# A change to a kernel

A Trainium2 kernel in raw Bass. Each change is traced through the code before it is run; then its result is given, and at the end why.

## The inputs

From the reference program:

~~~python
kernel_name = 'mk_decoder_postln_d1_seqx_r8_f0cf71'
~~~

The reference program's inputs, by name, type and shape:

~~~text
x: float32 [8, 256, 128]
ctx_1024: float32 [8, 256, 128]
mask_BxSxS2_ik1: int32 [8, 256, 256]
L0_attn_Wq: float32 [4, 128, 128]
L0_attn_bq: float32 [4, 128]
L0_attn_Wk: float32 [4, 128, 128]
L0_attn_bk: float32 [4, 128]
L0_attn_Wv: float32 [4, 128, 128]
L0_attn_bv: float32 [4, 128]
L0_attn_Wo: float32 [4, 128, 128]
L0_attn_bo: float32 [4, 128]
L0_attn_ln1_s: float32 [4, 128]
L0_attn_ln1_b: float32 [4, 128]
L0_attn_W1: float32 [4, 128, 512]
L0_attn_b1: float32 [4, 512]
L0_attn_W2: float32 [4, 512, 128]
L0_attn_b2: float32 [4, 128]
L0_attn_ln2_s: float32 [4, 128]
L0_attn_ln2_b: float32 [4, 128]
L0_xattn_w_q: float32 [128, 128]
L0_xattn_b_q: float32 [128]
L0_xattn_w_k: float32 [128, 128]
L0_xattn_b_k: float32 [128]
L0_xattn_w_v: float32 [128, 128]
L0_xattn_b_v: float32 [128]
L0_xattn_w_o: float32 [128, 128]
L0_xattn_b_o: float32 [128]
L0_ffn_positions: int32 [128]
L0_ffn_theta: float32 [32]
L0_ffn_gamma1: float32 [128]
L0_ffn_gamma2: float32 [128]
L0_ffn_q_w: float32 [128, 1024]
L0_ffn_q_b: float32 [1024]
L0_ffn_k_w: float32 [128, 1024]
L0_ffn_k_b: float32 [1024]
L0_ffn_v_w: float32 [128, 1024]
L0_ffn_v_b: float32 [1024]
L0_ffn_o_w: float32 [1024, 128]
L0_ffn_o_b: float32 [128]
L0_ffn_router_w: float32 [128, 31]
L0_ffn_router_b: float32 [31]
L0_ffn_sh_w1: float32 [128, 128]
L0_ffn_sh_b1: float32 [128]
L0_ffn_sh_w2: float32 [128, 128]
L0_ffn_sh_b2: float32 [128]
L0_ffn_re_w1: float32 [31, 128, 128]
L0_ffn_re_b1: float32 [31, 128]
L0_ffn_re_w2: float32 [31, 128, 128]
L0_ffn_re_b2: float32 [31, 128]
~~~

## The kernel

This version passes the check below. Parts that the changes do not touch are left out, as marked.

~~~python
import concourse.bass as bass
from concourse import mybir
from contextlib import ExitStack
B, S, D = 8, 256, 128
NBLK = 4
FF = 512
FC = FF // 128
GT = 512
NG = B * S // GT
TPG = GT // 128
NT = B * S // 128
NROW = 9 + FC
BIAS = {"bq": 0, "bk": 1, "bv": 2, "bo": 3, "b2": 4, "ln1_s": 5, "ln1_b": 6, "ln2_s": 7, "ln2_b": 8, "b1": 9}
XH, XK = 16, 8
BIG = -2.0 ** 100
H, HD = 16, 64
HT = H // 2
HQ = H // 4
E = 31
INV_2PI = 0.15915494309189535
TWO_PI_PARTS = (6.28125, 0.0019350051879882812, 3.0199159819567e-07)
HALF_PI = 1.5707963267948966
PI_BELOW = 3.1415925
def program(nc, t, out):
# ... lines 25 to 28 left out
    ACT = mybir.ActivationFunctionType
    ALU = mybir.AluOpType
    ctx = ExitStack()
    with ctx:
        def sb(name, shape, dt=f32):
            return ctx.enter_context(nc.sbuf_tensor(name, shape, dt))
        AREA = 33 * 1024 + 512
# ... lines 36 to 55 left out
        def shared_r(name, shape):
            at = area_at + 4 * cursor[0]
            shared(shape)
            return nc.alloc_sbuf_tensor_at(name, shape, f32r, offset=at)
        def sem(name):
            return ctx.enter_context(nc.semaphore(name))
        psum = ctx.enter_context(nc.psum_tensor("psum", [128, 8, 512], f32))
        bank = [psum[:, i, :] for i in range(8)]
        ident = sb("ident", [128, 128])
# ... lines 65 to 76 left out
        xT = sb("xT", [128, NG, GT])
# ... lines 78 to 84 left out
        KV = sb("KV", [128, B])
# ... lines 86 to 91 left out
        rT = sb("rT", [128, NG, GT])
# ... lines 93 to 102 left out
        xcol = sb("xcol", [128, 3])
        bqs = sb("bqs", [128, 1])
        cxT = shared([128, GT], at=0)
        maskb = shared([128, TPG, S], bf16)
        qfull = shared([128, GT])
        kfull = shared([128, GT])
        qparts = shared_r("qparts", [128, 2, GT])
        kparts = shared_r("kparts", [128, 2, GT])
        QS = shared_r("QS", [128, 4, GT])
        KS = shared_r("KS", [128, 4, GT])
        negmax = sb("negmax", [128, 4, 2, 2])
        P = shared([128, 4, 2, 2, S])
        PT = shared([128, 2, 2, 512])
# ... lines 116 to 118 left out
        cnrm = shared([128, 4, GT])
        place = shared_r("place", [128, 2, 2, 4 * 128])
        VX = shared([128, TPG, XH, 32], at=27 * 1024)
        ctxk = shared([128, TPG, D])
        maskI = shared([128, TPG, S], i32)
        wx = shared([128, 4, D])
        wxT = shared([128, 4, D])
        wxp = shared([128, 4, 4, 32])
        woP = shared([128, 4, D])
# ... lines 128 to 158 left out
        QR = shared([128, HT, GT])
        KR = shared([128, HT, GT])
# ... lines 161 to 208 left out
        s_r = sem("residual_summed")
# ... lines 210 to 227 left out
        s_mb = sem("mask_ready")
        s_vones = sem("ones_column_set")
        s_xq = sem("cross_q_done")
        s_s0 = sem("cross_first_heads_scored")
        s_qf = sem("cross_q_scaled")
        s_qh = sem("cross_q_high_part")
        s_ql = sem("cross_q_rest")
        s_kh = sem("cross_k_high_part")
        s_kl = sem("cross_k_rest")
        s_plc = sem("placing_matrices_set")
        s_qpl = sem("cross_q_placed")
        s_kpl = sem("cross_k_placed")
        s_qm = sem("cross_q_ready")
        s_ks = sem("cross_k_rows_ready")
        s_ct = sem("context_transposed")
        s_ctc = sem("context_ready")
        s_xk = sem("cross_k_done")
        s_kt = sem("cross_k_ready")
        s_xv = sem("cross_v_done")
        s_vx = sem("cross_v_ready")
        s_s = sem("cross_scores_done")
        s_nm = sem("cross_max_ready")
        s_e = sem("cross_exp_done")
        s_t = sem("cross_probs_transposed")
        s_pt = [sem(f"cross_probs_ready{r}") for r in range(2)]
# ... lines 253 to 257 left out
        s_wo2 = sem("cross_projected")
# ... lines 259 to 310 left out
        CW = 19
        ORDER = [("qkv", 0), ("qkv", 1), ("z", 0), ("qkv", 2), ("z", 1), ("qkv", 3), ("z", 2), ("z", 3),
# ... lines 313 to 317 left out
        PARTS = ((0, 0, 1, 1), (0, 1, 0, 1))
        ACT_COPIES = (1, 3)
        XU = 16
        LNPOS = {("in1", g): g for g in range(4)} | {("in2", g): 4 + g for g in range(4)}
# ... lines 322 to 338 left out
            def block_weight(name, blk):
                w = t["L0_attn_" + name]
                return w[blk] if isinstance(blk, int) else w[bass.ds(blk, 1), :, :].rearrange("a p n -> (a p) n")
            def load_qkv(blk):
                for j, n in enumerate(("Wq", "Wk", "Wv")):
                    sp.dma_start(wqkvo[:, j, :], block_weight(n, blk)).then_inc(s_wqkv, 16)
            def load_o(blk):
                sp.dma_start(wqkvo[:, 3, :], block_weight("Wo", blk)).then_inc(s_wo, 16)
            def load_ff(blk):
                sp.dma_start(w1[:, :], block_weight("W1", blk)).then_inc(s_wff, 16)
                sp.dma_start(w2[:, :, :], block_weight("W2", blk).rearrange("(c p) n -> p c n", p=128)).then_inc(s_wff, 16)
            def load_cross(g):
                sp.dma_start(ctxk[:, :, :], ctxin[:, bass.ds(g * TPG, TPG), :]).then_inc(s_ctx, 16)
            def load_mask(g):
                sp.dma_start(maskI[:, :, :], mskin[:, bass.ds(g * TPG, TPG), :]).then_inc(s_msk, 16)
# ... lines 354 to 406 left out
            def expert(slot, used, w1_src, w2_src, b1_src):
                sp.wait_ge(m_y, used)
                sp.dma_start(we1[:, slot, :], w1_src).then_inc(m_w[slot], 16)
                sp.dma_start(we2[:, slot, :], w2_src).then_inc(m_w[slot], 16)
                sp.dma_start(b1s[:, slot:slot + 1], b1_src).then_inc(m_w[slot], 16)
# ... lines 412 to 451 left out
            def root(g, n, eps):
                pool.wait_ge(s_mv, n + 1)
                pool.tensor_tensor(ve[:, g, :], mv[:, g, :, 1], eps[:, 0:TPG], ALU.add).then_inc(s_ve, 1)
                pool.wait_ge(s_ve, n + 1)
                pool.tensor_tensor(rstd[:, g, :], ve[:, g, :], mhalf[:, 0:TPG], ALU.pow).then_inc(s_rs, 1)
# ... lines 457 to 490 left out
            def rms_root(k):
                pool.wait_ge(s_ss, NT * (k + 1))
                pool.tensor_tensor(ssm[:, k, :], ss[:, k, :], inv_d[:, :], ALU.mult).then_inc(s_rms, 1)
                pool.wait_ge(s_rms, 3 * k + 1)
                pool.tensor_tensor(sse[:, k, :], ssm[:, k, :], eps_o[:, :], ALU.add).then_inc(s_rms, 1)
                pool.wait_ge(s_rms, 3 * k + 2)
                pool.tensor_tensor(rms[:, k, :], sse[:, k, :], mhalf[:, :], ALU.pow).then_inc(s_rms, 1)
# ... lines 498 to 510 left out
        def _(act):
            for g in range(NG):
                act.wait_ge(s_xin, g + 1)
                act.activation(xT[:, g, :], bank[g % 2][:, :], ACT.Copy).then_inc(s_xr, 1)
            with act.Fori(0, NBLK) as blk:
                act.wait_ge(s_bcur, blk + 1)
                for what, g in ORDER:
                    n = NG * blk + g
                    pq, pk = bank[3 * (g % 2)], bank[3 * (g % 2) + 1]
                    if what == "qkv":
# ... lines 521 to 524 left out
                        act.activation(ek[:, g % 2, :], pk[:, :], ACT.Exp, bias=bcur[:, 1:2])
                        act.activation(rk[:, g % 2, :], pk[:, :], ACT.Relu, bias=bcur[:, 1:2]).then_inc(s_ek, 1)
                        act.activation(eq[:, g % 2, :], pq[:, :], ACT.Exp, bias=bcur[:, 0:1])
                        act.activation(rq[:, g % 2, :], pq[:, :], ACT.Relu, bias=bcur[:, 0:1]).then_inc(s_eq, 1)
                    if what == "z":
                        act.wait_ge(s_Q, n + 1)
# ... lines 531 to 537 left out
                    if what == "o":
                        act.wait_ge(s_o, n + 1)
                        act.activation(a1[:, g % 2, :], bank[6 + g % 2][:, :], ACT.Gelu_apprx_tanh,
                                       bias=bcur[:, 3:4]).then_inc(s_a1, 1)
                        act.wait_ge(s_a1, n + 1)
                        if g >= 2:
                            act.wait_ge(s_r, 8 * blk + g - 1)
                        act.activation(a2[:, g % 2, :], a1[:, g % 2, :], ACT.Gelu_apprx_tanh).then_inc(s_a2, 1)
                    if what in ("back1", "back2"):
                        ln = (g if what == "back1" else NG + g)
                        act.wait_ge(s_tb, 8 * blk + ln + 1)
                        if what == "back1":
                            act.activation(x1T[:, g, :], bank[6 + g % 2][:, :], ACT.Identity, bias=bcur[:, 6:7],
                                           scale=bcur[:, 5:6]).then_inc(s_x1, 1)
                        else:
                            act.activation(xT[:, g, :], bank[6 + g % 2][:, :], ACT.Identity, bias=bcur[:, 8:9],
                                           scale=bcur[:, 7:8]).then_inc(s_xr, 1)
                    if what == "ff1":
                        for c in range(FC):
                            act.wait_ge(s_h, FC * n + c + 1)
                            act.activation(hT[:, g % 2, c, :], bank[(FC * g + c) % 3][:, :], ACT.Gelu_apprx_tanh,
                                           bias=bcur[:, 9 + c:10 + c]).then_inc(s_hg, 1)
                    if what == "ff2":
                        act.wait_ge(s_f, n + 1)
                        if g >= 2:
                            act.wait_ge(s_r, 8 * blk + NG + g - 1)
                        act.activation(fT[:, g % 2, :], bank[3][:, :], ACT.Gelu_apprx_tanh, bias=bcur[:, 4:5])\
                            .then_inc(s_fg, 1)
            for g in range(NG):
                act.wait_ge(s_tb, 8 * NBLK + g + 1)
                act.activation(xT[:, g, :], bank[6 + g % 2], ACT.Copy).then_inc(s_xr, 1)
            act.wait_ge(s_bqs, 1)
            with act.Fori(0, NG) as g:
                act.wait_ge(s_xq, g + 1)
                act.activation(qfull[:, :], bank[7], ACT.Identity, bias=bqs[:, 0:1], scale=float(XK) ** -0.5).then_inc(s_qf, 1)
                act.wait_ge(s_qf, g + 1)
                act.activation(qparts[:, 0, :], qfull[:, :], ACT.Copy).then_inc(s_qh, 1)
                for i in range(2):
                    act.wait_ge(s_qpl, 2 * g + i + 1)
                    act.activation(QS[:, 2 * i:2 * i + 2, :], psum[:, 2 * i:2 * i + 2, :], ACT.Copy).then_inc(s_qm, 1)
                def keep(q):
                    act.wait_ge(s_pv, XU * g + 4 * q + 4)
                    act.activation(cnrm[:, :, q * 128:(q + 1) * 128], bank[6 + q % 2].rearrange("p (m n) -> p m n", m=4),
                                   ACT.Copy).then_inc(s_raw, 1)
                for u in range(XU + 2):
                    q, t4 = u // 4, u % 4
                    if u < XU:
# ... lines 585 to 587 left out
                        for r in range(2):
                            for mm in range(2):
                                c = 4 * t4 + 2 * r + mm
                                last = act.activation(P[:, u % 4, r, mm, :], psum[:, 2 * (u % 2) + r, mm * S:(mm + 1) * S],
                                                      ACT.Exp, bias=negmax[:, u % 4, r, mm:mm + 1],
                                                      accum_out=rsum[:, q, c:c + 1])
                        last.then_inc(s_e, 1)
                    v = u - 2
                    if v >= 0 and v % 4 in ACT_COPIES:
                        if v >= 2:
                            act.wait_ge(s_pv, XU * g + v - 1)
                        act.wait_ge(s_t, 2 * (XU * g + v) + 2)
                        act.activation(PT[:, v % 2, 1, :], bank[5], ACT.Copy).then_inc(s_pt[1], 1)
                    if u % 4 == 2 and u > 4:
                        keep(u // 4 - 1)
                keep(TPG - 1)
            for g in range(NG):
                act.wait_ge(s_xnt, g + 1)
                act.activation(xnT[:, g, :], bank[g % 2], ACT.Identity, scale=ccol[:, 0:1]).then_inc(s_xnT, 1)
            for k in range(2):
                act.wait_ge(s_ang, 7 * k + 7)
                act.activation(cs[:, 3 - k, :], rp[:, 0, k, S:2 * S], ACT.Sin).then_inc(s_tab, 1)
            act.wait_ge(s_tab, 2)
            for k in range(2):
                act.activation(cs[:, 1 - k, :], cs[:, 3 - k, :], ACT.Copy, scale=HD ** -0.5).then_inc(s_tab, 1)
            with act.Fori(0, NG) as g:
                def keep(q, th):
                    act.wait_ge(c_pv, XU * g + 4 * q + 2 * th + 2)
                    act.activation(cw[:, 4 * th:4 * th + 4, q * 128:(q + 1) * 128],
                                   bank[6 + th].rearrange("p (m n) -> p m n", m=4), ACT.Copy).then_inc(c_raw, 1)
# ... lines 618 to 634 left out
            for g in range(NG):
                act.wait_ge(s_xnt, NG + g + 1)
                act.activation(anT[:, g, :], bank[g % 2], ACT.Identity, scale=ccol[:, 1:2]).then_inc(s_xnT, 1)
            act.wait_ge(m_st, 3)
            act.activation(lg[:, :, :], lg[:, :, :], ACT.Exp).then_inc(m_ex, 1)
# ... lines 640 to 642 left out
            def gelu(e, e2, g, first):
                k = NG * e + g
                act.wait_ge(m_h, k + 1)
                if not first:
                    act.wait_ge(m_y, k - 1)
                act.activation(hE[:, g % 2, :], bank[g % 2], ACT.Gelu, bias=b1s[:, e2:e2 + 1]).then_inc(m_hg, 1)
            for e in range(2):
                for g in range(NG):
# ... lines 651 to 659 left out
        def _(dve):
# ... lines 661 to 667 left out
            def norm(g, n):
                dve.wait_ge(s_tin, n + 1)
                src = bank[4 + g % 2]
                for i in range(TPG):
                    nc.vector.bn_stats(st[:, g, i, :], src[:, i * D:(i + 1) * D]).then_inc(s_st, 1)
                dve.wait_ge(s_st, TPG * n + TPG)
                nc.vector.memset(hold[:, :], 0.0)
                for i in range(TPG):
                    last = nc.vector.bn_aggr(mv[:, g, i, :], st[:, g, i, :])
                last.then_inc(s_mv, 1)
            def apply(g, n):
                dve.wait_ge(s_rs, n + 1)
                src = bank[4 + g % 2]
                for i in range(TPG):
                    last = nc.vector.tensor_scalar(ntok[:, g, i, :], src[:, i * D:(i + 1) * D], mv[:, g, i, 0:1],
                                                   rstd[:, g, i:i + 1], ALU.subtract, ALU.mult)
                last.then_inc(s_nt, 1)
            with dve.Fori(0, NBLK) as blk:
# ... lines 686 to 689 left out
                for what, g in ORDER:
                    n = NG * blk + g
                    pv = bank[3 * (g % 2) + 2]
                    if what == "qkv":
# ... lines 694 to 703 left out
                        nc.vector.scalar_tensor_tensor(Qt[:, g, :], eq[:, g % 2, :], 1.0, rq[:, g % 2, :],
                                                       ALU.add, ALU.add).then_inc(s_Q, 1)
                        dve.wait_ge(s_K, 2 * n + 2)
                        for h in range(2):
# ... lines 708 to 739 left out
            dve.wait_ge(s_wxT, 1)
            nc.vector.tensor_copy(wxT[:, :, :].rearrange("p a b -> p (a b)"), bank[0]).then_inc(s_wxc, 1)
            dve.wait_ge(s_wxT, 2)
            nc.vector.tensor_copy(xcol[:, :], bank[1][:, 0:3]).then_inc(s_wxc, 1)
            dve.wait_ge(s_wxT, 3)
            nc.vector.tensor_copy(woP[:, :, :].rearrange("p a b -> p (a b)"), bank[2]).then_inc(s_wxc, 1)
            dve.wait_ge(s_wxc, 3)
            nc.vector.tensor_scalar(bqs[:, :], xcol[:, 0:1], float(XK) ** -0.5, None, ALU.mult).then_inc(s_bqs, 1)
            with dve.Fori(0, NG) as g:
                dve.wait_ge(s_msk, 16 * g + 16)
                nc.vector.tensor_scalar(maskb[:, :, :], maskI[:, :, :], 0, BIG, ALU.is_equal, ALU.mult).then_inc(s_mb, 1)
                dve.wait_ge(s_ct, g + 1)
                nc.vector.tensor_copy(cxT[:, :], bank[6]).then_inc(s_ctc, 1)
                dve.wait_ge(s_xk, g + 1)
                nc.vector.tensor_scalar(kfull[:, :], bank[5], xcol[:, 1:2], None, ALU.add).then_inc(s_kt, 1)
                dve.wait_ge(s_kt, g + 1)
                nc.vector.tensor_copy(kparts[:, 0, :], kfull[:, :]).then_inc(s_kh, 1)
                dve.wait_ge(s_qh, g + 1)
                nc.vector.tensor_tensor(qparts[:, 1, :], qfull[:, :], qparts[:, 0, :].bitcast(f32), ALU.subtract).then_inc(s_ql, 1)
                dve.wait_ge(s_kh, g + 1)
                nc.vector.tensor_tensor(kparts[:, 1, :], kfull[:, :], kparts[:, 0, :].bitcast(f32), ALU.subtract).then_inc(s_kl, 1)
                dve.wait_ge(s_xv, g + 1)
                for k in range(TPG):
                    last = nc.vector.tensor_tensor(VX[:, k, :, 0:XK],
                                                   bank[4][:, k * D:(k + 1) * D].rearrange("p (h d) -> p h d", d=XK),
                                                   bvx[:, :].rearrange("p (h d) -> p h d", d=XK), ALU.add)
                last.then_inc(s_vx, 1)
                for i in range(2):
                    dve.wait_ge(s_kpl, 2 * g + i + 1)
                    nc.vector.tensor_copy(KS[:, 2 * i:2 * i + 2, :], psum[:, 4 + 2 * i:6 + 2 * i, :]).then_inc(s_ks, 1)
                def row_max(u):
                    dve.wait_ge(s_s, XU * g + u + 1)
                    nc.vector.tensor_reduce(out=negmax[:, u % 4, :, :],
                                            in_=psum[:, 2 * (u % 2):2 * (u % 2) + 2, :].rearrange("p r (m k) -> p r m k", m=2),
                                            axis=mybir.AxisListType.X, op=ALU.max, negate=True).then_inc(s_nm, 1)
                row_max(0)
                row_max(1)
                for u in range(XU + 1):
                    if u < XU:
                        q, t4 = u // 4, u % 4
                        dve.wait_ge(s_e, XU * g + u + 1)
                        nc.vector.reciprocal(rinv[:, q, 4 * t4:4 * t4 + 4], rsum[:, q, 4 * t4:4 * t4 + 4]).then_inc(s_ri, 1)
                    if u + 2 < XU:
                        row_max(u + 2)
                    if u:
                        v = u - 1
                        if v >= 2:
                            dve.wait_ge(s_pv, XU * g + v - 1)
                        for r in range(1 if v % 4 in ACT_COPIES else 2):
                            dve.wait_ge(s_t, 2 * (XU * g + v) + r + 1)
                            nc.vector.tensor_copy(PT[:, v % 2, r, :], bank[4 + r]).then_inc(s_pt[r], 1)
                dve.wait_ge(s_wo2, g + 1)
                nc.vector.scalar_tensor_tensor(rT[:, bass.ds(g, 1), :].rearrange("p a n -> p (a n)"), bank[1], xcol[:, 2:3],
                                               xT[:, bass.ds(g, 1), :].rearrange("p a n -> p (a n)"),
                                               ALU.add, ALU.add).then_inc(s_r, 1)
            for g in range(NG):
                norm(g, 8 * NBLK + NG + g)
                apply(g, 8 * NBLK + NG + g)
            dve.wait_ge(s_crT, 1)
            nc.vector.tensor_copy(ccol[:, :], bank[2][:, 0:2 + 4 * HQ]).then_inc(s_cc, 1)
            nc.vector.tensor_copy(sel2[:, :].rearrange("p (h d) -> p h d", d=HD),
                                  ident[0:H, 0:H].unsqueeze(2).to_broadcast([H, H, HD])).then_inc(s_sel2, 1)
            x2 = ntok[:, :, :, :].rearrange("p g t d -> p (g t) d")
            xnr = rT[:, :, :].rearrange("p g (t d) -> p (g t) d", d=D)
            ao = xT[:, :, :].rearrange("p g (t d) -> p (g t) d", d=D)
            def squares(k, src):
                for i in range(NT):
                    if NT * k + i >= 2:
                        dve.wait_ge(s_ss, NT * k + i - 1)
                    nc.vector.scalar_tensor_tensor(sq2[:, i % 2, :], src[:, i, :], 1.0, src[:, i, :], ALU.mult, ALU.mult,
                                                   accum_out=ss[:, k, i:i + 1]).then_inc(s_ss, 1)
            def scaled(k, src):
                dve.wait_ge(s_rms, 3 * k + 3)
                for i in range(NT):
                    last = nc.vector.tensor_scalar(xnr[:, i, :], src[:, i, :], rms[:, k, i:i + 1], None, ALU.mult)
                    if i % TPG == TPG - 1:
                        last.then_inc(s_xnr, 1)
# ... lines 817 to 821 left out
            for k in range(2):
                red, kf = rp[:, 0, k, S:2 * S], rp[:, 0, 2, 0:S]
                if k == 0:
                    nc.vector.tensor_copy(kf, posi[:, :]).then_inc(s_af, 1)
                    dve.wait_ge(s_af, 1)
                    nc.vector.tensor_scalar(a, kf, thc[:, 0:1], None, ALU.mult).then_inc(s_af, 1)
                    dve.wait_ge(s_af, 2)
                nc.vector.tensor_scalar(ki, a, INV_2PI, 0.25 * k, ALU.mult, ALU.add).then_inc(s_ang, 1)
                dve.wait_ge(s_ang, 7 * k + 1)
                nc.vector.tensor_copy(kf, ki).then_inc(s_ang, 1)
                src = a
                for n, part in enumerate(TWO_PI_PARTS):
                    dve.wait_ge(s_ang, 7 * k + 2 + n)
                    nc.vector.scalar_tensor_tensor(red, kf, -part, src, ALU.mult, ALU.add).then_inc(s_ang, 1)
                    src = red
                dve.wait_ge(s_ang, 7 * k + 5)
                nc.vector.tensor_scalar(red, red, HALF_PI * k, None, ALU.add).then_inc(s_ang, 1)
                dve.wait_ge(s_ang, 7 * k + 6)
                nc.vector.tensor_scalar(red, red, -PI_BELOW, PI_BELOW, ALU.max, ALU.min).then_inc(s_ang, 1)
# ... lines 841 to 875 left out
                def row_max(u):
                    w = 128 * (u // 4 % 2 + 1)
                    dve.wait_ge(c_s, XU * g + u + 1)
                    nc.vector.tensor_reduce(out=negmax[:, u % 4, :, :],
                                            in_=psum[:, 2 * (u % 2):2 * (u % 2) + 2, 0:2 * w].rearrange("p r (m k) -> p r m k", m=2),
                                            axis=mybir.AxisListType.X, op=ALU.max, negate=True).then_inc(c_nm, 1)
# ... lines 882 to 956 left out
            def add(e, g, first=False):
                k = NG * e + g
                if not first:
                    dve.wait_ge(m_a, k)
                dve.wait_ge(m_y, k + 1)
                for i in range(TPG):
                    n = g * TPG + i
                    last = nc.vector.scalar_tensor_tensor(res[:, n, :], bank[2 + g % 2][:, i * D:(i + 1) * D],
                                                          gate[:, n, bass.ds(e, 1)], res[:, n, :], ALU.mult, ALU.add)
                last.then_inc(m_a, 1)
# ... lines 967 to 993 left out
        def _(pe):
# ... lines 995 to 1004 left out
            def to_tokens(g, n, free):
                pe.wait_ge(s_r, n + 1)
                if free is not None:
                    pe.wait_ge(s_nt, free)
                for i in range(TPG):
                    last = nc.tensor.transpose(bank[4 + g % 2][:, i * D:(i + 1) * D], rT[:, g, i * 128:(i + 1) * 128], ident[:, :])
                last.then_inc(s_tin, 1)
            def back(g, n, free_sem, free):
                pe.wait_ge(s_nt, n + 1)
                if free is not None:
                    pe.wait_ge(free_sem, free)
                for i in range(TPG):
                    last = nc.tensor.transpose(bank[6 + g % 2][:, i * 128:(i + 1) * 128], ntok[:, g, i, :], ident[:, :])
                last.then_inc(s_tb, 1)
            pe.wait_ge(s_bcol, 1)
            pe.wait_ge(s_x0, NG)
            with pe.Fori(0, NBLK) as blk:
                for what, g in ORDER:
# ... lines 1023 to 1033 left out
                    if what == "o":
# ... lines 1035 to 1037 left out
                        if g >= 2:
                            pe.wait_ge(s_a1, n - 1)
                        nc.tensor.matmul(bank[6 + g % 2][:, :], wqkvo[:, 3, :], Vt[:, g, :], start=True, stop=True).then_inc(s_o, 1)
                    if what == "in1":
                        to_tokens(g, 8 * blk + g, 8 * blk + g - 1 if g >= 2 else None)
# ... lines 1043 to 1048 left out
                    if what == "ff1":
# ... lines 1050 to 1052 left out
                        for c in range(FC):
# ... lines 1054 to 1056 left out
                            nc.tensor.matmul(bank[k % 3][:, :], w1[:, c * 128:(c + 1) * 128], x1T[:, g, :],
                                             start=True, stop=True).then_inc(s_h, 1)
                    if what == "ff2":
                        if g:
# ... lines 1061 to 1072 left out
            last.then_inc(s_wxT, 1)
            nc.tensor.transpose(bank[1][:, 0:3], xrow[:, :], ident[0:3, 0:3]).then_inc(s_wxT, 1)
            pe.wait_ge(s_wpad, 1)
            for mp in range(4):
# ... lines 1077 to 1079 left out
            pe.wait_ge(s_plc, 1)
            pe.wait_ge(s_ident, 3)
            pe.wait_ge(s_xr, NG * NBLK + 2 * NG)
            with pe.Fori(0, NG) as g:
                nc.tensor.matmul(bank[7], wxT[:, 0, :], xT[:, bass.ds(g, 1), :].rearrange("p a n -> p (a n)"),
                                 start=True, stop=True).then_inc(s_xq, 1)
                pe.wait_ge(s_ctx, 16 * g + 16)
                for k in range(TPG):
                    last = nc.tensor.transpose(bank[6][:, k * D:(k + 1) * D], ctxk[:, k, :], ident[:, :])
                last.then_inc(s_ct, 1)
                pe.wait_ge(s_ctc, g + 1)
                nc.tensor.matmul(bank[5], wxT[:, 1, :], cxT[:, :], start=True, stop=True).then_inc(s_xk, 1)
                for k in range(TPG):
                    last = nc.tensor.matmul(bank[4][:, k * D:(k + 1) * D], cxT[:, k * D:(k + 1) * D], wxT[:, 2, :],
                                            start=True, stop=True)
                last.then_inc(s_xv, 1)
                pe.wait_ge(s_r, 8 * NBLK + NG + g)
                def placed(w, parts, t4):
                    for part in range(2):
                        last = nc.tensor.matmul(bank[4 * w + t4], place[:, w, part, t4 * 128:(t4 + 1) * 128],
                                                parts[:, part, :], start=(part == 0), stop=(part == 1))
                    return last
                pe.wait_ge(s_qh, g + 1)
                pe.wait_ge(s_ql, g + 1)
                for t4 in range(4):
                    last = placed(0, qparts, t4)
                    if t4 % 2:
                        last.then_inc(s_qpl, 1)
                pe.wait_ge(s_kl, g + 1)
                pe.wait_ge(s_vx, g + 1)
                for t4 in range(4):
                    last = placed(1, kparts, t4)
                    if t4 % 2:
                        last.then_inc(s_kpl, 1)
                pe.wait_ge(s_mb, g + 1)
                pe.wait_ge(s_qm, 2 * g + 2)
                pe.wait_ge(s_ks, 2 * g + 2)
                def scores(u):
                    q, t4 = u // 4, u % 4
                    kc = slice(q // 2 * S, q // 2 * S + S)
                    def head(r, mm):
                        rows = slice(32 * (2 * r + mm), 32 * (2 * r + mm) + 32)
                        return nc.tensor.matmul(bank[2 * (u % 2) + r][:, mm * S:(mm + 1) * S],
                                                QS[rows, t4, q * 128:(q + 1) * 128], KS[rows, t4, kc],
                                                start=False, stop=True, skip_group_check=True)
                    for r in range(2):
                        nc.tensor.matmul(bank[2 * (u % 2) + r], identb[:, :],
                                         maskb[:, q, :].unsqueeze(1).to_broadcast([128, 2, S]), start=True, stop=False,
                                         skip_group_check=True)
                        head(r, 0).then_inc(s_s0, 1)
                    for r in range(2):
                        pe.wait_ge(s_s0, 2 * (XU * g + u) + r + 1)
                        last = head(r, 1)
                    last.then_inc(s_s, 1)
                def turn(u):
                    pe.wait_ge(s_pn, XU * g + u + 1)
                    for r in range(2):
                        if u:
                            pe.wait_ge(s_pt[r], XU * g + u)
                        for mm in range(2):
                            for kt in range(2):
                                c = (2 * mm + kt) * 128
                                last = nc.tensor.transpose(bank[4 + r][:, c:c + 128], P[:, u % 4, r, mm, kt * 128:(kt + 1) * 128],
                                                           ident[:, :])
                        last.then_inc(s_t, 1)
                def values(u):
                    q, t4 = u // 4, u % 4
                    if t4 == 0:
                        pe.wait_ge(s_raw, TPG * g + q - 1) if q >= 2 else None
                    for r in range(2):
                        pe.wait_ge(s_pt[r], XU * g + u + 1)
                    for kt in range(2):
                        for j in range(4):
                            c = (2 * (j % 2) + kt) * 128
                            last = nc.tensor.matmul(bank[6 + q % 2][32 * j:32 * j + 32, t4 * 128:(t4 + 1) * 128],
                                                    VX[:, 2 * (q // 2) + kt, 4 * t4 + j, :],
                                                    PT[:, u % 2, j // 2, c:c + 128], start=(kt == 0), stop=(kt == 1),
                                                    skip_group_check=True)
                    last.then_inc(s_pv, 1)
                scores(0)
                scores(1)
                for u in range(XU + 2):
                    if u + 2 < XU:
                        pe.wait_ge(s_e, XU * g + u + 1)
                        scores(u + 2)
                    if 1 <= u <= XU:
                        turn(u - 1)
                    if u >= 2:
                        values(u - 2)
                pe.wait_ge(s_raw, TPG * g + TPG)
                for mp in range(4):
                    last = nc.tensor.matmul(bank[1], woP[:, mp, :], cnrm[:, mp, :], start=(mp == 0), stop=(mp == 3))
                last.then_inc(s_wo2, 1)
            for g in range(NG):
                to_tokens(g, 8 * NBLK + NG + g, 8 * NBLK + NG + g - 1 if g >= 2 else None)
            pe.wait_ge(s_cw, 16 * CW)
            NC = 2
# ... lines 1177 to 1182 left out
            def turn_scaled(k):
                for g in range(NG):
                    pe.wait_ge(s_xnr, NG * k + g + 1)
                    if g >= 2:
                        pe.wait_ge(s_xnT, NG * k + g - 1)
                    for i in range(TPG):
                        last = nc.tensor.transpose(bank[g % 2][:, i * 128:(i + 1) * 128], xnr[:, g * TPG + i, :], ident[:, :])
                    last.then_inc(s_xnt, 1)
# ... lines 1191 to 1195 left out
            with pe.Fori(0, NG) as g:
# ... lines 1197 to 1207 left out
                for k in range(2 * TPG):
                    if k >= 2:
                        pe.wait_ge(s_vc, 2 * TPG * g + k - 1)
                    nc.tensor.matmul(bank[4 + k % 2], xcur[:, k // 2 * 128:(k // 2 + 1) * 128], vw[:, k % 2 * 512:k % 2 * 512 + 512],
                                     start=True, stop=True).then_inc(s_cv, 1)
                for i in range(2):
                    pe.wait_ge(s_qr[i], 128 * (HQ * g + HQ))
                pe.wait_ge(s_rp, 2 * HQ * g + 2 * HQ)
                def scores(u):
                    q, tp = u // 4, u % 4
                    qt = q % 2
                    w = 128 * (qt + 1)
                    k0 = q // 2 * S
                    for r in range(2):
                        nc.tensor.matmul(bank[2 * (u % 2) + r][:, 0:2 * w], identb[:, :],
                                         maskc[:, qt, 0:w].unsqueeze(1).to_broadcast([128, 2, w]), start=True, stop=False,
                                         skip_group_check=True)
                    for mm in range(2):
                        for r in range(2):
                            rows = slice(64 * r, 64 * r + 64)
                            last = nc.tensor.matmul(bank[2 * (u % 2) + r][:, mm * w:(mm + 1) * w],
                                                    QR[rows, 2 * tp + mm, q * 128:(q + 1) * 128],
                                                    KR[rows, 2 * tp + mm, k0:k0 + w],
                                                    start=False, stop=True, skip_group_check=True)
                    last.then_inc(c_s, 1)
                def turn(u):
                    nk = u // 4 % 2 + 1
                    pe.wait_ge(c_e, XU * g + u + 1)
                    for r in range(2):
                        if u:
                            pe.wait_ge(c_pt, 2 * (XU * g + u) + r - 1)
                        for mm in range(2):
                            for kt in range(nk):
                                c = (nk * mm + kt) * 128
                                last = nc.tensor.transpose(bank[4 + r][:, c:c + 128], Pc[:, u % 2, r, mm, kt * 128:(kt + 1) * 128],
                                                           ident[:, :])
                        last.then_inc(c_t, 1)
                def values(u):
                    q, tp = u // 4, u % 4
                    nk = q % 2 + 1
                    if tp % 2 == 0 and q:
                        pe.wait_ge(c_raw, 2 * TPG * g + 2 * q + tp // 2 - 1)
                    pe.wait_ge(c_pt, 2 * (XU * g + u) + 2)
                    for mm in range(2):
                        tt = 2 * tp + mm
                        for kt in range(nk):
                            for r in range(2):
                                c = (nk * mm + kt) * 128
                                last = nc.tensor.matmul(bank[6 + tp // 2][64 * r:64 * r + 64, tt % 4 * 128:tt % 4 * 128 + 128],
                                                        Vc[:, 2 * (q // 2) + kt, (2 * tt + r) * HD:(2 * tt + r + 1) * HD],
                                                        PTc[:, u % 2, r, c:c + 128], start=(kt == 0), stop=(kt == nk - 1),
                                                        skip_group_check=True)
                    last.then_inc(c_pv, 1)
# ... lines 1261 to 1303 left out
            def hidden(e, slot, g, first):
                k = NG * e + g
                if not first:
                    pe.wait_ge(m_hg, k - 1)
                nc.tensor.matmul(bank[g % 2], we1[:, slot, :], anT[:, g, :], start=True, stop=True).then_inc(m_h, 1)
            def output(e, slot, g, first):
                k = NG * e + g
                pe.wait_ge(m_hg, k + 1)
                if not first:
                    pe.wait_ge(m_a, k - 1)
                for i in range(TPG):
                    last = nc.tensor.matmul(bank[2 + g % 2][:, i * D:(i + 1) * D], hE[:, g % 2, i * 128:(i + 1) * 128], we2[:, slot, :],
                                            start=True, stop=True)
                last.then_inc(m_y, 1)
            def pair(e0, loads, first):
                for slot in range(2):
                    e = e0 + slot
                    pe.wait_ge(m_w[slot], 48 * loads)
                    hidden(e, slot, 0, first and slot == 0)
                    for g in range(NG):
                        if g + 1 < NG:
                            hidden(e, slot, g + 1, first and slot == 0 and g == 0)
                        output(e, slot, g, first and slot == 0 and g < 2)
# ... lines 1327 to 1330 left out
_OUT = (B, S, D)
def kernel(**inputs):
# ... lines 1333 to 1338 left out
    for name, a in inputs.items():
        a = _np.ascontiguousarray(a)
        arrays["in_" + name] = a
        t[name] = nc.dram_tensor("in_" + name, a.shape, _mybir.dt.from_np(a.dtype), kind="ExternalInput").ap()
    o = nc.dram_tensor("out_0", _OUT, _mybir.dt.float32, kind="ExternalOutput").ap()
# ... lines 1344 to 1347 left out
~~~

## The check

Each version is built for the chip and then run in the instruction-level simulator with its race detector on. The run must end, and the outputs must be finite and agree with the reference within bounds. A version can fail by a data race, a semaphore race, a deadlock, NaN or inf, wrong values, a read of memory that it has not written, or a refusal by the build. The simulator fills memory that was never written with NaN and refuses most reads of bytes that still belong to an earlier tile.

## Change 1, to the kernel above

~~~diff
--- before.py
+++ after.py
@@ -567,14 +567,16 @@
                 act.wait_ge(s_tb, 8 * NBLK + g + 1)
                 act.activation(xT[:, g, :], bank[6 + g % 2], ACT.Copy).then_inc(s_xr, 1)
             act.wait_ge(s_bqs, 1)
-            with act.Fori(0, NG) as g:
+            def cross_q(g):
                 act.wait_ge(s_xq, g + 1)
-                act.activation(qfull[:, :], bank[7], ACT.Identity, bias=bqs[:, 0:1], scale=float(XK) ** -0.5).then_inc(s_qf, 1)
+                act.activation(qfull[:, :], bank[0], ACT.Identity, bias=bqs[:, 0:1], scale=float(XK) ** -0.5).then_inc(s_qf, 1)
                 act.wait_ge(s_qf, g + 1)
                 act.activation(qparts[:, 0, :], qfull[:, :], ACT.Copy).then_inc(s_qh, 1)
+            def cross_q_rows(g):
                 for i in range(2):
                     act.wait_ge(s_qpl, 2 * g + i + 1)
                     act.activation(QS[:, 2 * i:2 * i + 2, :], psum[:, 2 * i:2 * i + 2, :], ACT.Copy).then_inc(s_qm, 1)
+            def cross_attention(g, following):
                 def keep(q):
                     act.wait_ge(s_pv, XU * g + 4 * q + 4)
                     act.activation(cnrm[:, :, q * 128:(q + 1) * 128], bank[6 + q % 2].rearrange("p (m n) -> p m n", m=4),
@@ -592,6 +594,8 @@
                                                       ACT.Exp, bias=negmax[:, u % 4, r, mm:mm + 1],
                                                       accum_out=rsum[:, q, c:c + 1])
                         last.then_inc(s_e, 1)
+                    if u == XU - 1 and following is not None:
+                        cross_q(following)
                     v = u - 2
                     if v >= 0 and v % 4 in ACT_COPIES:
                         if v >= 2:
@@ -600,7 +604,14 @@
                         act.activation(PT[:, v % 2, 1, :], bank[5], ACT.Copy).then_inc(s_pt[1], 1)
                     if u % 4 == 2 and u > 4:
                         keep(u // 4 - 1)
+                if following is not None:
+                    cross_q_rows(following)
                 keep(TPG - 1)
+            cross_q(0)
+            cross_q_rows(0)
+            with act.Fori(0, NG - 1) as g:
+                cross_attention(g, g + 1)
+            cross_attention(NG - 1, None)
             for g in range(NG):
                 act.wait_ge(s_xnt, g + 1)
                 act.activation(xnT[:, g, :], bank[g % 2], ACT.Identity, scale=ccol[:, 0:1]).then_inc(s_xnT, 1)
@@ -745,28 +756,39 @@
             nc.vector.tensor_copy(woP[:, :, :].rearrange("p a b -> p (a b)"), bank[2]).then_inc(s_wxc, 1)
             dve.wait_ge(s_wxc, 3)
             nc.vector.tensor_scalar(bqs[:, :], xcol[:, 0:1], float(XK) ** -0.5, None, ALU.mult).then_inc(s_bqs, 1)
-            with dve.Fori(0, NG) as g:
+            def cross_mask(g):
                 dve.wait_ge(s_msk, 16 * g + 16)
                 nc.vector.tensor_scalar(maskb[:, :, :], maskI[:, :, :], 0, BIG, ALU.is_equal, ALU.mult).then_inc(s_mb, 1)
+            def cross_context(g):
                 dve.wait_ge(s_ct, g + 1)
-                nc.vector.tensor_copy(cxT[:, :], bank[6]).then_inc(s_ctc, 1)
+                nc.vector.tensor_copy(cxT[:, :], bank[1]).then_inc(s_ctc, 1)
+            def cross_k(g):
                 dve.wait_ge(s_xk, g + 1)
-                nc.vector.tensor_scalar(kfull[:, :], bank[5], xcol[:, 1:2], None, ALU.add).then_inc(s_kt, 1)
+                nc.vector.tensor_scalar(kfull[:, :], bank[2], xcol[:, 1:2], None, ALU.add).then_inc(s_kt, 1)
+                dve.wait_ge(s_qh, g + 1)
+                nc.vector.tensor_tensor(qparts[:, 1, :], qfull[:, :], qparts[:, 0, :].bitcast(f32), ALU.subtract).then_inc(s_ql, 1)
                 dve.wait_ge(s_kt, g + 1)
                 nc.vector.tensor_copy(kparts[:, 0, :], kfull[:, :]).then_inc(s_kh, 1)
-                dve.wait_ge(s_qh, g + 1)
-                nc.vector.tensor_tensor(qparts[:, 1, :], qfull[:, :], qparts[:, 0, :].bitcast(f32), ALU.subtract).then_inc(s_ql, 1)
                 dve.wait_ge(s_kh, g + 1)
                 nc.vector.tensor_tensor(kparts[:, 1, :], kfull[:, :], kparts[:, 0, :].bitcast(f32), ALU.subtract).then_inc(s_kl, 1)
+            def cross_k_rows(g):
+                for i in range(2):
+                    dve.wait_ge(s_kpl, 2 * g + i + 1)
+                    nc.vector.tensor_copy(KS[:, 2 * i:2 * i + 2, :], psum[:, 2 * i:2 * i + 2, :]).then_inc(s_ks, 1)
+            def cross_v(g):
                 dve.wait_ge(s_xv, g + 1)
                 for k in range(TPG):
                     last = nc.vector.tensor_tensor(VX[:, k, :, 0:XK],
-                                                   bank[4][:, k * D:(k + 1) * D].rearrange("p (h d) -> p h d", d=XK),
+                                                   bank[5][:, k * D:(k + 1) * D].rearrange("p (h d) -> p h d", d=XK),
                                                    bvx[:, :].rearrange("p (h d) -> p h d", d=XK), ALU.add)
                 last.then_inc(s_vx, 1)
-                for i in range(2):
-                    dve.wait_ge(s_kpl, 2 * g + i + 1)
-                    nc.vector.tensor_copy(KS[:, 2 * i:2 * i + 2, :], psum[:, 4 + 2 * i:6 + 2 * i, :]).then_inc(s_ks, 1)
+            def cross_sum(g):
+                dve.wait_ge(s_wo2, g + 1)
+                gg = slice(g, g + 1) if isinstance(g, int) else bass.ds(g, 1)
+                nc.vector.scalar_tensor_tensor(rT[:, gg, :].rearrange("p a n -> p (a n)"), bank[6], xcol[:, 2:3],
+                                               xT[:, gg, :].rearrange("p a n -> p (a n)"),
+                                               ALU.add, ALU.add).then_inc(s_r, 1)
+            def cross_attention(g, following):
                 def row_max(u):
                     dve.wait_ge(s_s, XU * g + u + 1)
                     nc.vector.tensor_reduce(out=negmax[:, u % 4, :, :],
@@ -781,6 +803,9 @@
                         nc.vector.reciprocal(rinv[:, q, 4 * t4:4 * t4 + 4], rsum[:, q, 4 * t4:4 * t4 + 4]).then_inc(s_ri, 1)
                     if u + 2 < XU:
                         row_max(u + 2)
+                    if u == XU - 1 and following is not None:
+                        cross_mask(following)
+                        cross_context(following)
                     if u:
                         v = u - 1
                         if v >= 2:
@@ -788,10 +813,19 @@
                         for r in range(1 if v % 4 in ACT_COPIES else 2):
                             dve.wait_ge(s_t, 2 * (XU * g + v) + r + 1)
                             nc.vector.tensor_copy(PT[:, v % 2, r, :], bank[4 + r]).then_inc(s_pt[r], 1)
-                dve.wait_ge(s_wo2, g + 1)
-                nc.vector.scalar_tensor_tensor(rT[:, bass.ds(g, 1), :].rearrange("p a n -> p (a n)"), bank[1], xcol[:, 2:3],
-                                               xT[:, bass.ds(g, 1), :].rearrange("p a n -> p (a n)"),
-                                               ALU.add, ALU.add).then_inc(s_r, 1)
+                if following is not None:
+                    cross_k(following)
+                    cross_k_rows(following)
+                    cross_v(following)
+                cross_sum(g)
+            cross_mask(0)
+            cross_context(0)
+            cross_k(0)
+            cross_k_rows(0)
+            cross_v(0)
+            with dve.Fori(0, NG - 1) as g:
+                cross_attention(g, g + 1)
+            cross_attention(NG - 1, None)
             for g in range(NG):
                 norm(g, 8 * NBLK + NG + g)
                 apply(g, 8 * NBLK + NG + g)
@@ -1080,62 +1114,68 @@
             pe.wait_ge(s_plc, 1)
             pe.wait_ge(s_ident, 3)
             pe.wait_ge(s_xr, NG * NBLK + 2 * NG)
-            with pe.Fori(0, NG) as g:
-                nc.tensor.matmul(bank[7], wxT[:, 0, :], xT[:, bass.ds(g, 1), :].rearrange("p a n -> p (a n)"),
+            def cross_inputs(g, last_g):
+                if last_g is not None:
+                    pe.wait_ge(s_e, XU * last_g + XU - 1)
+                gg = slice(g, g + 1) if isinstance(g, int) else bass.ds(g, 1)
+                nc.tensor.matmul(bank[0], wxT[:, 0, :], xT[:, gg, :].rearrange("p a n -> p (a n)"),
                                  start=True, stop=True).then_inc(s_xq, 1)
                 pe.wait_ge(s_ctx, 16 * g + 16)
                 for k in range(TPG):
-                    last = nc.tensor.transpose(bank[6][:, k * D:(k + 1) * D], ctxk[:, k, :], ident[:, :])
+                    last = nc.tensor.transpose(bank[1][:, k * D:(k + 1) * D], ctxk[:, k, :], ident[:, :])
                 last.then_inc(s_ct, 1)
+            def cross_keys(g, last_g):
+                if last_g is not None:
+                    pe.wait_ge(s_e, XU * last_g + XU)
                 pe.wait_ge(s_ctc, g + 1)
-                nc.tensor.matmul(bank[5], wxT[:, 1, :], cxT[:, :], start=True, stop=True).then_inc(s_xk, 1)
+                nc.tensor.matmul(bank[2], wxT[:, 1, :], cxT[:, :], start=True, stop=True).then_inc(s_xk, 1)
+            def placed(w, parts, done):
+                for t4 in (2 * done, 2 * done + 1):
+                    for part in range(2):
+                        last = nc.tensor.matmul(bank[t4], place[:, w, part, t4 * 128:(t4 + 1) * 128], parts[:, part, :],
+                                                start=(part == 0), stop=(part == 1))
+                return last
+            def cross_rows(g):
+                pe.wait_ge(s_qh, g + 1)
+                pe.wait_ge(s_ql, g + 1)
+                for i in range(2):
+                    placed(0, qparts, i).then_inc(s_qpl, 1)
+                pe.wait_ge(s_kl, g + 1)
+                for i in range(2):
+                    pe.wait_ge(s_qm, 2 * g + i + 1)
+                    placed(1, kparts, i).then_inc(s_kpl, 1)
+            def cross_values(g, last_g):
+                if last_g is not None:
+                    pe.wait_ge(s_pt[1], XU * last_g + XU)
                 for k in range(TPG):
-                    last = nc.tensor.matmul(bank[4][:, k * D:(k + 1) * D], cxT[:, k * D:(k + 1) * D], wxT[:, 2, :],
+                    last = nc.tensor.matmul(bank[5][:, k * D:(k + 1) * D], cxT[:, k * D:(k + 1) * D], wxT[:, 2, :],
                                             start=True, stop=True)
                 last.then_inc(s_xv, 1)
-                pe.wait_ge(s_r, 8 * NBLK + NG + g)
-                def placed(w, parts, t4):
-                    for part in range(2):
-                        last = nc.tensor.matmul(bank[4 * w + t4], place[:, w, part, t4 * 128:(t4 + 1) * 128],
-                                                parts[:, part, :], start=(part == 0), stop=(part == 1))
-                    return last
-                pe.wait_ge(s_qh, g + 1)
-                pe.wait_ge(s_ql, g + 1)
-                for t4 in range(4):
-                    last = placed(0, qparts, t4)
-                    if t4 % 2:
-                        last.then_inc(s_qpl, 1)
-                pe.wait_ge(s_kl, g + 1)
-                pe.wait_ge(s_vx, g + 1)
-                for t4 in range(4):
-                    last = placed(1, kparts, t4)
-                    if t4 % 2:
-                        last.then_inc(s_kpl, 1)
-                pe.wait_ge(s_mb, g + 1)
-                pe.wait_ge(s_qm, 2 * g + 2)
-                pe.wait_ge(s_ks, 2 * g + 2)
-                def scores(u):
+            def cross_attention(g, following):
+                def head(u, r, mm):
                     q, t4 = u // 4, u % 4
-                    kc = slice(q // 2 * S, q // 2 * S + S)
-                    def head(r, mm):
-                        rows = slice(32 * (2 * r + mm), 32 * (2 * r + mm) + 32)
-                        return nc.tensor.matmul(bank[2 * (u % 2) + r][:, mm * S:(mm + 1) * S],
-                                                QS[rows, t4, q * 128:(q + 1) * 128], KS[rows, t4, kc],
-                                                start=False, stop=True, skip_group_check=True)
+                    rows = slice(32 * (2 * r + mm), 32 * (2 * r + mm) + 32)
+                    return nc.tensor.matmul(bank[2 * (u % 2) + r][:, mm * S:(mm + 1) * S],
+                                            QS[rows, t4, q * 128:(q + 1) * 128], KS[rows, t4, q // 2 * S:q // 2 * S + S],
+                                            start=False, stop=True, skip_group_check=True)
+                def scores0(u):
                     for r in range(2):
                         nc.tensor.matmul(bank[2 * (u % 2) + r], identb[:, :],
-                                         maskb[:, q, :].unsqueeze(1).to_broadcast([128, 2, S]), start=True, stop=False,
+                                         maskb[:, u // 4, :].unsqueeze(1).to_broadcast([128, 2, S]), start=True, stop=False,
                                          skip_group_check=True)
-                        head(r, 0).then_inc(s_s0, 1)
+                        head(u, r, 0).then_inc(s_s0, 1)
+                def scores1(u):
                     for r in range(2):
                         pe.wait_ge(s_s0, 2 * (XU * g + u) + r + 1)
-                        last = head(r, 1)
+                        last = head(u, r, 1)
                     last.then_inc(s_s, 1)
                 def turn(u):
                     pe.wait_ge(s_pn, XU * g + u + 1)
                     for r in range(2):
                         if u:
                             pe.wait_ge(s_pt[r], XU * g + u)
+                        elif r:
+                            pe.wait_ge(s_vx, g + 1)
                         for mm in range(2):
                             for kt in range(2):
                                 c = (2 * mm + kt) * 128
@@ -1144,6 +1184,8 @@
                         last.then_inc(s_t, 1)
                 def values(u):
                     q, t4 = u // 4, u % 4
+                    if u == 0:
+                        pe.wait_ge(s_r, 8 * NBLK + NG + g)
                     if t4 == 0:
                         pe.wait_ge(s_raw, TPG * g + q - 1) if q >= 2 else None
                     for r in range(2):
@@ -1156,20 +1198,41 @@
                                                     PT[:, u % 2, j // 2, c:c + 128], start=(kt == 0), stop=(kt == 1),
                                                     skip_group_check=True)
                     last.then_inc(s_pv, 1)
-                scores(0)
-                scores(1)
+                pe.wait_ge(s_mb, g + 1)
+                pe.wait_ge(s_qm, 2 * g + 2)
+                pe.wait_ge(s_ks, 2 * g + 2)
+                for u in range(2):
+                    scores0(u)
+                    scores1(u)
                 for u in range(XU + 2):
                     if u + 2 < XU:
                         pe.wait_ge(s_e, XU * g + u + 1)
-                        scores(u + 2)
+                        scores0(u + 2)
+                    if u >= 2:
+                        values(u - 2)
+                    if u + 2 < XU:
+                        scores1(u + 2)
                     if 1 <= u <= XU:
                         turn(u - 1)
-                    if u >= 2:
-                        values(u - 2)
+                    if following is not None:
+                        if u == XU - 2:
+                            cross_inputs(following, g)
+                        if u == XU - 1:
+                            cross_keys(following, g)
+                if following is not None:
+                    cross_rows(following)
+                    cross_values(following, g)
                 pe.wait_ge(s_raw, TPG * g + TPG)
                 for mp in range(4):
-                    last = nc.tensor.matmul(bank[1], woP[:, mp, :], cnrm[:, mp, :], start=(mp == 0), stop=(mp == 3))
+                    last = nc.tensor.matmul(bank[6], woP[:, mp, :], cnrm[:, mp, :], start=(mp == 0), stop=(mp == 3))
                 last.then_inc(s_wo2, 1)
+            cross_inputs(0, None)
+            cross_keys(0, None)
+            cross_rows(0)
+            cross_values(0, None)
+            with pe.Fori(0, NG - 1) as g:
+                cross_attention(g, g + 1)
+            cross_attention(NG - 1, None)
             for g in range(NG):
                 to_tokens(g, 8 * NBLK + NG + g, 8 * NBLK + NG + g - 1 if g >= 2 else None)
             pe.wait_ge(s_cw, 16 * CW)
~~~

### Trace

1. The hunks in order.
   - ACT: the loop splits into `cross_q` (reads bank 0 instead of 7), `cross_q_rows` and `cross_attention`. The next group's q work goes after exp 15, and its QS copy goes before `keep(3)`.
   - DVE: mask and context (bank 1 for 6) of the next group move to trip 15. k (bank 2 for 5), KS (banks 0-3 for 4-7) and v (bank 5 for 4) follow the loop. The sum reads bank 6 for 1. `ql` moves ahead of `kh`.
   - PE: `cross_inputs` runs at trip 14, `cross_keys` at 15, `cross_rows` and `cross_values` after 17. Scores are split around `values`. The waits on `s_vx` and `s_r` move into `turn(0)` and `values(0)`. The output matmul uses bank 6.
   - All three engines run `Fori(0, NG - 1)` plus a static last group.

2. Trip counts. The prologue handles following = 0, the Fori with g = 0,1,2 handles 1,2,3, and the last group prepares nothing. Each of `s_xq`, `s_ct`, `s_xk`, `s_xv`, `s_mb` and `s_vx` ends at 4, and `s_qpl`, `s_kpl`, `s_qm` and `s_ks` at 8, as before. `isinstance(g, int)` picks a slice or `bass.ds(g, 1)`, so `g + 1` as an expression takes the second form.

3. Are banks 0 and 1 free at PE trip 14? Scores 14 used banks 0,1. `pe.wait_ge(s_e, XU * last_g + XU - 1)` at g=0 is 15, so exp 0..14 are done. Exp 14 uses negmax 14, so the row maximum must precede it; the line that waits for it is left out and unchanged. At trip 15 `s_e >= 16` frees banks 2,3 before bank 2 is written.

4. Does ACT block PE? ACT at u=15 waits `s_xq >= 2` before copying v=13. PE reaches `cross_inputs` after `values(12)`, which needs both `s_pt` at 13, and `turn(13)`, which needs the same and `s_pn` 14. v=12 is a DVE copy (12 % 4 = 0) in DVE trip 13, and v=11 was copied by ACT in trip 13. Neither needs ACT past exp 15. The `s_ctx` value 32 comes from an SP loop that is left out; a prefetch gated on the previous `s_ct` would supply it.

5. Does DVE block PE? DVE trip 15 waits `s_e >= 16`, `s_msk >= 32` and `s_ct >= 2`, then copies v=14. PE at trip 15 does `values(13)` (ACT's v=13, issued after `cross_q`), `turn(14)`, then waits `s_ctc >= 2`. DVE's context copy comes before its v=14 copy, so PE passes. Trip 16: `values(14)` gets v=14, then `turn(15)`. DVE trip 16 copies half 0 of v=15 and ACT trip 17 copies half 1 (`s_pv >= 14` from `values(13)`, `s_t >= 32`). PE trip 17 runs `values(15)`. No cycle.

6. A middle trip with the new order, u=5: PE waits `s_e >= 6`, issues `scores0(7)`, then `values(3)`, which needs ACT's copy of v=3. ACT does that in trip 5 after exp 5, whose scores were issued in PE trip 3, and after `turn(3)` in PE trip 4. DVE trip 4 needs scores 6, also from PE trip 4. `scores1(7)` is not needed by any of these. For `keep(2)` in ACT trip 14, `s_pv >= 12` is from `values(11)` in PE trip 13. This closes.

7. Split scores. `scores0` opens a bank with `start=True`, heads (r,0) add; `values` writes banks 6 or 7 in between and clears no bits of banks 0-3. Head (r,1) uses another row tile of the same bank, which the Trainium skill's PSUM page forbids concurrently with head (r,0). `pe.wait_ge(s_s0, 2 * (XU * g + u) + r + 1)` remains before each; with u=7 that is 15 and 16, met by those heads in order.

8. Placed rows. q pair 0 writes banks 0,1: bank 0's reader is before `s_qh`, bank 1's before `s_ctc`. q pair 1 writes banks 2,3; bank 2 is read by the `kfull` instruction. Is that read covered now that `ql` precedes the `s_kt` wait? PE waits `s_ql`, incremented by a later DVE instruction. The Trainium skill calls the VectorE queue strict FIFO and says the pipe drains between ops; that page warns only that a later read of just-written data may be stale. Here `ql` reads `qfull` and `qparts`, covered by `s_qh`, and the dependence on `kfull` still has `dve.wait_ge(s_kt, g + 1)`. The bank 2 input was consumed before `ql` finished, so the suspicion closes.

9. k rows reuse the same banks: `pe.wait_ge(s_qm, 2 * g + i + 1)` makes ACT's QS copy of each pair finish first. DVE's KS copy waits `s_kpl`; scores wait `s_ks >= 2 * g + 2`. ACT reaches `cross_q_rows` after its v=15 copy, before `keep(3)`, so the placed q copies do not await `s_raw`. PE asks for `s_raw` at 4g+4 only after `cross_values`. No cycle.

10. SBUF lifetimes. `maskb` is rewritten after `s_e` shows all 16 scores done, QS and KS likewise. `qfull` and `qparts` half 0: ACT passed `s_xq` 2, issued after PE's waits on the old `s_ql` and after the old placed matmuls. `qparts` half 1 and `kparts`: DVE saw the old `s_kpl`. `cxT`: DVE saw the old `s_xv`. VX is read by `values(15)`, and DVE writes it after the new `s_xv`; PE matmuls complete in program order, so `values(15)` is done. VX columns 8 on are untouched.

11. Banks 4 to 7 across groups. Bank 5 for v: `s_pt[1] >= 16 * last_g + 16`. Next `turn(0)` half 1 waits `s_vx`; half 0 in bank 4 was copied before `values(15)` passed `s_pt[0]`. The bank 6 output matmul waits `s_raw >= 4g+4`, so `keep(2)` is done, and the next `values(0)` waits `s_r >= 36 + g`, after the sum of group g-1. Bank 7 was read by `keep(3)`, under the same `s_raw`. `cnrm` is rewritten by the next `keep(0)`, behind `s_pv` increments later than the output matmul.

12. `s_pt[1]` has two incrementing engines. `turn(u)` waits for count 16g+u before a new transpose feeds the next copy, so increments stay ordered. The added wait in `cross_values` takes the final count, already seen by `values(15)`.

13. First use at group 0. Bank 1 is now written by the first context transpose, and bank 2 by the k matmul, after DVE read them into `xcol` and `woP`. The printed PE lines show no `s_wxc` wait. The first q matmul needs `wxT`, so the passing code must order at least the first copy, probably in the left-out lines next to the `mp` loop; whether the count there is 3 is not shown. Bank 2 is safe anyway: `s_ctc` is from a DVE instruction after all three copies. Bank 1 rests on that unseen wait, or on others such as `s_plc` or `s_xr`. ACT waits `s_bqs` only after its last `s_xr`, so `s_xr` gives nothing here.

14. Weighing. Every printed count closes, and no cycle appears at the group boundary. The riskiest new access is the placed k matmul into banks 0-3 just emptied of q, closed by `pe.wait_ge(s_qm, 2 * g + i + 1)`. The remaining doubts are the unseen `s_wxc` count for bank 1 at the start, where a count below 2 would give a data race, and the unseen SP and Pool loops. The forecast is a pass.

Verdict before the run: it passes the check (chance of passing: 84 in 100).

### Result

The version passed the check.

## Why change 1 passed

A near version failed with a data race:

~~~text
PsumBankConflict: PSUM bank conflict (core 0): DVE READ(psum) and the earlier PE WRITE(psum) both use PSUM bank 4, partitions 0-31, and nothing orders them: the earlier instruction is PE instruction #2038 and engine DVE is only synchronized with PE instructions through #2034.
Prior Instruction I-5095 :  PE Matmult out=[dt.float32@psum_set+2432:[[4096, 128], [1, 128]]] in=[dt.float32@ident_set:[[128, 128], [1, 128]], dt.float32@rT_set+384:[[2048, 128], [1, 128]]] start_tensor_calc=True stop_tensor_calc=True is_transpose=True tile_size=(128, 128) tile_position=(0, 0)  update:S[transposed_to_tokens]++1
[cut]
~~~

From that version to this one:

~~~diff
--- before.py
+++ after.py
@@ -786,5 +786,5 @@
                 dve.wait_ge(s_wo2, g + 1)
                 gg = slice(g, g + 1) if isinstance(g, int) else bass.ds(g, 1)
-                nc.vector.scalar_tensor_tensor(rT[:, gg, :].rearrange("p a n -> p (a n)"), bank[4], xcol[:, 2:3],
+                nc.vector.scalar_tensor_tensor(rT[:, gg, :].rearrange("p a n -> p (a n)"), bank[6], xcol[:, 2:3],
                                                xT[:, gg, :].rearrange("p a n -> p (a n)"),
                                                ALU.add, ALU.add).then_inc(s_r, 1)
@@ -1175,7 +1175,5 @@
                         if u:
                             pe.wait_ge(s_pt[r], XU * g + u)
-                        elif r == 0:
-                            pe.wait_ge(s_r, 8 * NBLK + NG + g)
-                        else:
+                        elif r:
                             pe.wait_ge(s_vx, g + 1)
                         for mm in range(2):
@@ -1187,4 +1185,6 @@
                 def values(u):
                     q, t4 = u // 4, u % 4
+                    if u == 0:
+                        pe.wait_ge(s_r, 8 * NBLK + NG + g)
                     if t4 == 0:
                         pe.wait_ge(s_raw, TPG * g + q - 1) if q >= 2 else None
@@ -1223,8 +1223,7 @@
                     cross_rows(following)
                     cross_values(following, g)
-                pe.wait_ge(s_pt[0], XU * g + XU)
                 pe.wait_ge(s_raw, TPG * g + TPG)
                 for mp in range(4):
-                    last = nc.tensor.matmul(bank[4], woP[:, mp, :], cnrm[:, mp, :], start=(mp == 0), stop=(mp == 3))
+                    last = nc.tensor.matmul(bank[6], woP[:, mp, :], cnrm[:, mp, :], start=(mp == 0), stop=(mp == 3))
                 last.then_inc(s_wo2, 1)
             cross_inputs(0, None)
~~~

The easiest place to break is the exit from the last group, where `cross_sum(3)` can still be reading the projection when PE reaches `to_tokens(0, ...)`. That call waits only for `s_r` at least 37, which group 0's sum already supplied. It then writes `bank[4 + g % 2]`, bank 4. Here the output matmul and the sum both use `bank[6]`, while `to_tokens` uses banks 4 and 5, so they do not meet.

The near version put both on `bank[4]`. Its message pins the write: offset 2432 is 4 * 512 + 384, and the source is `rT_set+384`, the fourth transpose of `to_tokens` for g = 0. DVE was synchronized through #2034, likely the last output matmul behind `s_wo2`. Four transposes later is #2038. The DVE read is likely group 3's sum.

Between groups the near version had `pe.wait_ge(s_r, 8 * NBLK + NG + g)` in `turn(0)`, but no group follows the last one. For bank 6 the same wait stands in `values(0)`, and `s_raw` at 4g+4 covers ACT's earlier reads. In the kernel before the change the sum read bank 1, which `to_tokens` does not write. The rule comes from the message: one PSUM bank, two engines, nothing ordering them. The PSUM page agrees.

The trace in hindsight. The forecast was right. Step 11 decided most of it: bank 6 is safe between groups, by `s_raw` at 4g+4 and `s_r` at 36 + g. The trace has a gap, though: step 11 stops at "the next `values(0)`" and never takes the last group's sum against the `to_tokens` calls that follow, which is where the near version failed. Step 13 rested on a left-out `s_wxc` wait for bank 1, and steps 3 and 4 on unseen lines for negmax and for `s_ctx`. The pass settles those doubts for this simulator run only; nothing was run on a chip.

To carry over. When a software-pipelined loop moves a result to another PSUM bank, check that bank after the last trip too: take the code that follows the loop, and test whether its wait names the last trip's reader or is already met by an earlier trip's count.
